# A change to a kernel

A Trainium2 kernel in raw Bass. Each change is traced through the code before it is run; then its result is given, and at the end why.

## The inputs

From the reference program:

~~~python
kernel_name = 'mk_gnn_ffn_d1_gnn_r8_8cf8da'
~~~

The reference program's inputs, by name, type and shape:

~~~text
x: float32 [12500, 256]
src: int32 [200000]
dst: int32 [200000]
L0_gnn_W0_self: float32 [256, 256]
L0_gnn_W0_neigh: float32 [256, 256]
L0_gnn_b0: float32 [256]
L0_gnn_W1_self: float32 [256, 256]
L0_gnn_W1_neigh: float32 [256, 256]
L0_gnn_b1: float32 [256]
L0_gnn_W2_self: float32 [256, 256]
L0_gnn_W2_neigh: float32 [256, 256]
L0_gnn_b2: float32 [256]
L0_ffn_attention_mask: float32 [8, 1, 1, 512]
L0_ffn_wr: float32 [256, 1]
L0_ffn_br: float32 [1]
L0_ffn_w1: float32 [256, 1024]
L0_ffn_b1: float32 [1024]
L0_ffn_w2: float32 [1024, 256]
L0_ffn_b2: float32 [256]
~~~

## The kernel

This version passes the check below. Parts that the changes do not touch are left out, as marked.

~~~python
from contextlib import ExitStack
import numpy as np
import concourse.bass as bass
from concourse import mybir
ALU = mybir.AluOpType
ACT = mybir.ActivationFunctionType
AX = mybir.AxisListType
F32 = mybir.dt.float32
BF16 = mybir.dt.bfloat16
I32 = mybir.dt.int32
P = 128
GROUP = 4
RING = 16
RING_BLOCKS = RING // GROUP
LN_EPS = 1e-5
LAYERS = 3
PEEL = 6
LAST_LOOPED = 96
BATCH = 4
FIN_BUFS = 18
DENSE = 4
CHUNKS_PER_BLOCK = 4
GROUP_NODES = 4
COUNT_COLS = 100
DENSE_AT = 6
COUNT_AT = 4
COUNT_LOOPED = 4
SLOT_GROUPS = 4
COUNT_RING = 4
def gnn_ffn_program(nc, x, src, dst, w_self, w_neigh, b_gnn, wr, br, w1, b1, w2, b2, out):
    N, D = x.shape
    E = src.shape[0]
    H = w1.shape[1]
    KD, KH = D // P, H // P
    NT = -(-N // P)
    TAIL_ROWS = N - (NT - 1) * P
    TILES = -(-E // P)
    TAIL_EDGES = E - (TILES - 1) * P
    BLOCKS = -(-TILES // GROUP)
    TURN_TILES = RING
    HALF_TILES = TURN_TILES // 2
    HALF_BLOCKS = HALF_TILES // GROUP
    PADDED = -(-TILES // TURN_TILES) * TURN_TILES
    PADDED_BLOCKS = PADDED // GROUP
    TURNS_PER_LAYER = PADDED // TURN_TILES
    FULL_TURNS = BLOCKS // RING_BLOCKS
    LAST_BLOCKS = BLOCKS - FULL_TURNS * RING_BLOCKS
    PAIRS = BLOCKS + NT - 1
    CHUNKS = -(-PADDED // P)
    WHOLE = TILES // P
    SELECTED = max(1, N // 2) - 1
    DIGIT = 3
    TRIALS = 2 ** DIGIT - 1
    ROUNDS = (6, 6)
    BATCHES = NT // BATCH + 1
    BLOCK_BITS = BLOCKS.bit_length()
    assert 3 * BLOCK_BITS < 31 and NT % 2 == 0
    assert NT == LAST_LOOPED + 2 and BATCHES % 4 == 1 and RING >= 4 * BATCH and PAIRS % RING_BLOCKS == 0 and FULL_TURNS == TURNS_PER_LAYER - 1
    FFN_ROUNDS = 6
    T0_MAX = FULL_TURNS - 1
    COUNT_GROUPS = DENSE * P // GROUP_NODES
    COUNT_TURNS = COUNT_GROUPS // 8
    COUNT_END = COUNT_AT + COUNT_GROUPS // SLOT_GROUPS
    DENSE_BLOCKS = -(-NT // CHUNKS_PER_BLOCK)
    LOOPED_BLOCKS = DENSE_BLOCKS - 1
    DENSE_LAST = DENSE_AT + LOOPED_BLOCKS
    DENSE_WINDOWS = DENSE_LAST + 1
    REJOINED = DENSE_WINDOWS + 2 * DENSE - 1
    CLEAN = REJOINED + 4
    COUNT_LOOPS = [(COUNT_LOOPED, COUNT_END, 2), (COUNT_END, LAST_LOOPED, 2)]
    assert SLOT_GROUPS == 4 and (COUNT_LOOPED - COUNT_AT) % 2 == 0 and COUNT_LOOPED % 2 == 0 and COUNT_LOOPED >= 4
    TILE_BITS = TILES.bit_length()
    DENSE_LOOPS = [(DENSE_AT, DENSE_LAST, 2), (CLEAN, LAST_LOOPED, 2)]
    LOAD_LOOPS = [(DENSE_AT, DENSE_LAST - 2, 2), (CLEAN, LAST_LOOPED, 2)]
    assert COUNT_COLS == DENSE_BLOCKS * CHUNKS_PER_BLOCK and GROUP_NODES * COUNT_COLS < 512 and DENSE % 4 == 0
    assert LOOPED_BLOCKS % 2 == 0 and CLEAN % 2 == 0 and COUNT_END % 2 == 0 and COUNT_END < LAST_LOOPED
    assert COUNT_GROUPS == P and (NT - 1) % CHUNKS_PER_BLOCK == 1
    assert ROUNDS[0] == FFN_ROUNDS
    FIN_BATCHES = LAST_LOOPED // BATCH
    assert LAST_LOOPED % BATCH == 0 and FIN_BATCHES <= 2 * FIN_BUFS
    assert KD == 2 and NT > LAST_LOOPED + 1 and TAIL_EDGES < P and PADDED_BLOCKS > BLOCKS
    def rows(n):
        return TAIL_ROWS if isinstance(n, int) and n == NT - 1 else P
    table = [nc.dram_tensor(f"table{l}", (N, D), F32).ap() for l in range(LAYERS)]
    idx_dram = nc.dram_tensor("idx_dram", (P, PADDED + TURN_TILES), I32).ap()
    counts_dram = nc.dram_tensor("counts_dram", (DENSE_BLOCKS, P, COUNT_TURNS, CHUNKS_PER_BLOCK * 32), F32).ap()
    yw_dram = nc.dram_tensor("yw_dram", (N, D), F32).ap()
    with ExitStack() as ctx:
        def sb(name, shape, dt=F32):
            return ctx.enter_context(nc.sbuf_tensor(name, shape, dt))
        def psum(name, shape):
            return ctx.enter_context(nc.psum_tensor(name, shape, F32))
        def sem(name):
            return ctx.enter_context(nc.semaphore(name))
# ... lines 95 to 110 left out
        DENSE_A = COUNT_TURNS * CHUNKS_PER_BLOCK * 32
        DENSE_T = CHUNKS_PER_BLOCK * D
# ... lines 113 to 122 left out
        def build_area(cols):
            used[0] += cols
            return dense[:, used[0] - cols:used[0]]
# ... lines 126 to 139 left out
        zeros = sb("zeros", [P, P], BF16)
        ones = sb("ones", [P, P + 2])
        ones_bf = ones[:].bitcast(BF16)
        xb = [sb(f"xb{p}", [P, D]) for p in range(2)]
        feat = [sb(f"feat{p}", [P, D]) for p in range(2)]
        x1 = [sb(f"x1_{p}", [P, D]) for p in range(2)]
        featT = [sb(f"featT{p}", [P, KD, P]) for p in range(2)]
        spare = sb("spare", [P, BATCH * D])
        flag, cand = (sb(name, [P, NT])[:] for name in ("flag", "cand"))
        rest = sb("rest", [P, D])
        hidT = [sb(f"hidT{p}", [P, KH, P]) for p in range(2)]
        w_gnn2 = hidT[0][:].rearrange("p k n -> p (k n)").rearrange("p (k n) -> p k n", k=KD)
        yw = [sb(f"yw{p}", [P, D]) for p in range(2)]
        stats4 = [sb(f"stats4_{p}", [P, BATCH, 6]) for p in range(2)]
        mv4 = [sb(f"mv4_{p}", [P, BATCH, 2]) for p in range(2)]
        sd4 = [sb(f"sd4_{p}", [P, BATCH]) for p in range(2)]
        rstd4 = [sb(f"rstd4_{p}", [P, BATCH]) for p in range(2)]
        shift4 = [sb(f"shift4_{p}", [P, BATCH]) for p in range(2)]
        stats = [sb(f"stats{p}", [P, 6]) for p in range(2)]
        mv = [sb(f"mv{p}", [P, 2]) for p in range(2)]
        sd = [sb(f"sd{p}", [P, 1]) for p in range(2)]
        rstd = [sb(f"rstd{p}", [P, 1]) for p in range(2)]
        eps = sb("eps", [P, 1])
        ends_count = sb("ends_count", [P, 1])[:]
        group_end = sb("group_end", [P, 1])[:]
        deg = sb("deg", [P, 1])
        inv_deg = sb("inv_deg", [P, NT])
        weight = sb("weight", [P, NT])
        fin = [area[:, k * BATCH * D:(k + 1) * BATCH * D].rearrange("p (b d) -> p b d", d=D)
               for area, bufs in ((dense[:], 6), (gath[:].rearrange("p r d -> p (r d)"), 4), (spare[:], 1), (dst_f[:], 1),
                                  (w1_sb.rearrange("p k n -> p (k n)"), 2), (w2_flat, 2),
                                  (hidT[0][:].rearrange("p k n -> p (k n)"), 1),
                                  (hidT[1][:].rearrange("p k n -> p (k n)"), 1))
               for k in range(bufs)]
        FIN_AFTER_SUMS, FIN_AFTER_FFN = 6, 12
        lower_nodes = bias[:, 0, 0:P]
        fin_tail = y32
        assert len(fin) == FIN_BUFS
        part, trial, gains = (stats4[0][:].rearrange("p b s -> p (b s)")[:, k * TRIALS:(k + 1) * TRIALS]
                              for k in range(3))
        sel = inv_deg
        tied_counts = stats4[1][:].rearrange("p b s -> p (b s)")[:, 0:1]
        agg = [psum(f"agg{p}", [P, 512]) for p in range(2)]
        tp = psum("tp", [P, KD, 256])
        hid = psum("hid", [P, 2, 512])
        y0 = psum("y0", [P, 512])
        lo0 = psum("lo0", [P, 512])
        count_ps = psum("count_ps", [P, 512])
        dense_banks = [None, (lo0[:], hid[:, 1, :]), (lo0[:], count_ps[:])]
        dense_ps = [banks and [t[:, h * D:(h + 1) * D] for t in banks for h in range(2)] for banks in dense_banks]
        window_ids = [None if bank is None else [bank[:, p * P:(p + 1) * P] for p in range(2)]
                      for bank in (hid[:, 0, :], count_ps[:], None)]
        yb = [y0[:], hid[:, 0, :]]
        def product_ps(phase, p):
            return y0[:] if phase == 1 else yb[p]
        zT = [hidT[p][:, 0:2 * KD, :] for p in range(2)]
        totals_ps = agg[0][:, 0:TRIALS]
        tied_ps = agg[1][0:NT, 0:1]
        earlier_ps = tp[:, 0, 0:NT]
        hT = hid[:, 1, 0:KD * P].rearrange("p (k n) -> p k n", k=KD)
        FREE_WINDOWS = 48
        at = [FREE_WINDOWS * D]
        def scratch(cols, dt=F32):
            a = resid[:].rearrange("p n d -> p (n d)")[:, at[0]:at[0] + cols]
            at[0] += cols
            return a if dt == F32 else a.bitcast(dt)
        last_dst = scratch(BLOCKS, I32)
        last_win = scratch(BLOCKS, I32)
        last_winf = scratch(BLOCKS)
        before = scratch(BLOCKS)
        edge_i = scratch(2 * CHUNKS * P, I32).rearrange("p (s c e) -> p s c e", s=2, e=P)
        edge_f = scratch(2 * CHUNKS * P).rearrange("p (s c e) -> p s c e", s=2, e=P)
        idx_all = scratch(CHUNKS * P, I32)
        win_cnt = scratch(1)
        win_block = scratch(NT + 2, I32).rearrange("p (j t) -> p j t", t=2)
        shifted = scratch(NT, I32).rearrange("p (t j) -> p t j", t=2)
        assert at[0] <= LAST_LOOPED * D
        consts = sem("consts")
        w_loaded = sem("w_loaded")
        edges_loaded = sem("edges_loaded")
        last_loaded = sem("last_loaded")
        prep = sem("prep")
        bcast_ready = sem("bcast_ready")
        ends_T = sem("ends_T")
        edge_T = sem("edge_T")
        edge_T_copied = sem("edge_T_copied")
        steps_ready = sem("steps_ready")
        idx_stored = sem("idx_stored")
        idx_loaded = [sem(f"idx_loaded{h}") for h in range(2)]
        ids_ready = sem("ids_ready")
        src_loaded = sem("src_loaded")
        src_split = sem("src_split")
        ends_bcast = sem("ends_bcast")
        ends_done = sem("ends_done")
        group_T = sem("group_T")
        groups_ready = sem("groups_ready")
        count_hots = sem("count_hots")
        count_used = sem("count_used")
        count_ready = sem("count_ready")
        count_copied = sem("count_copied")
        counts_stored = sem("counts_stored")
        counts_loaded = [sem(f"counts_loaded{p}") for p in range(2)]
# ... lines 242 to 250 left out
        onehot_ready = sem("onehot_ready")
# ... lines 252 to 286 left out
        gelu_ready = sem("gelu_ready")
# ... lines 288 to 308 left out
        N_CONSTS = 12
        N_WEIGHTS = 16 * (2 * (LAYERS - 1) + LAYERS + 4)
        def upto(phase, n):
            return n + ((phase - 1) * NT + 1)
        def turned(phase, n):
            return n + ((phase - 2) * NT + 1)
        def over_windows(eng, depth, loops, slot):
            at_slot = 0
            for part, (begin, end, unroll) in enumerate(loops):
                for w in range(at_slot, begin):
                    slot(w, w // 2, w % 2, None)
                with eng.Fori(0, (end - begin) // unroll) as i:
                    for j in range(unroll):
                        slot(i * unroll + (begin + j), i * (unroll // 2) + (begin + j) // 2, (begin + j) % 2,
                             (part, i, j))
                at_slot = end
            for w in range(at_slot, NT + depth):
                slot(w, w // 2, w % 2, None)
        def window_of(layer, n, part):
            if layer == 0 or not exists(n):
                return n
            if isinstance(n, int):
                if n < DENSE_WINDOWS:
                    return n + DENSE
                if n < REJOINED:
                    turn, other = divmod(n - DENSE_WINDOWS, 2)
                    return DENSE_WINDOWS + DENSE + turn if other else turn
                return n
            return n + DENSE if part[0] == 0 else n
        def gathered(layer, w):
            return layer == 0 or not isinstance(w, int) or w >= DENSE
        def sub_spans(eng, first, end, parts):
            shift = parts.bit_length() - 1
            cuts = [eng.snap((first * (parts - k) + end * k) >> shift) for k in range(1, parts)]
            return list(zip([first] + cuts, cuts + [end]))
        def pair_spans(eng, first, end, parts):
            shift = parts.bit_length() - 1
            cuts = [eng.snap((first * (parts - k) + end * k) >> shift) if k else first for k in range(parts)]
            cuts = [eng.snap(cut + ((cut + end) & 1)) for cut in cuts]
            return list(zip(cuts, cuts[1:] + [end]))
        def parity(w, p):
            return w % 2 if isinstance(w, int) else p
        def first_block(eng):
            return (eng.value_load(skipped[0:1, 0:1], min_val=0, max_val=T0_MAX),
                    eng.value_load(skipped[0:1, 1:2], min_val=1, max_val=FULL_TURNS))
        def exists(n):
            return not isinstance(n, int) or 0 <= n < NT
        def earlier(half, p, delay):
            return half - (delay - p + 1) // 2
        def col(n):
            return bass.ds(n, 1) if not isinstance(n, int) else slice(n, n + 1)
        def half_of(layer, half, part, w):
            if isinstance(w, int):
                return w // 2
            return half + DENSE // 2 if layer and part[0] == 0 else half
        def window_rows(t, n):
            return t[n * P:n * P + rows(n), :] if isinstance(n, int) else t[bass.ds(n * P, P), :]
        def pair_blocks(eng):
            found = []
            def first_last(w_half, p):
                if p == 0:
                    packed = eng.value_load(win_blocks[0:1, col(w_half)], min_val=0, max_val=2 ** (3 * BLOCK_BITS) - 1)
                    mask = 2 ** BLOCK_BITS - 1
                    found[:] = [eng.snap(value, min_val=0, max_val=BLOCKS - 1) for value in
                                (packed & mask, (packed >> BLOCK_BITS) & mask, packed >> (2 * BLOCK_BITS))]
                return found[p], found[p + 1]
            return first_last
        def count_slot(w, part):
            if isinstance(w, int):
                return w - COUNT_AT if COUNT_AT <= w < COUNT_LOOPED else None
            return part[1] * 2 + (COUNT_LOOPED - COUNT_AT + part[2]) if part[0] == 0 else None
        def groups_of(slot):
            return [slot * SLOT_GROUPS + k for k in range(SLOT_GROUPS)]
        def group_bounds(eng):
            ends = []
            def end_of(value):
                return eng.snap(value, min_val=0, max_val=TILES - 1)
            def bounds_of(slot, first):
                def packed(k):
                    return eng.value_load(group_pairs[0:1, col(slot * 2 + k)], min_val=0, max_val=2 ** (2 * TILE_BITS) - 1)
                if first:
                    ends[:] = [end_of(packed(0) >> TILE_BITS)]
                bounds = []
                for k in range(SLOT_GROUPS // 2):
                    here = packed(k + 1)
                    mid, end = end_of(here & (2 ** TILE_BITS - 1)), end_of(here >> TILE_BITS)
                    bounds += [(ends[0], mid), (mid, end)]
                    ends[:] = [end]
                return bounds
            return bounds_of
        def over_batches(eng, slot, first, last):
            if first == 0:
                for q in range(4):
                    slot(0, q)
                first = 1
            if last > first:
                with eng.Fori(first, min(last, BATCHES // 4)) as turn:
                    for q in range(4):
                        slot(turn, q)
            if last > BATCHES // 4:
                for q in range(4):
                    slot(BATCHES // 4, q)
        def batch(turn, q, delay):
            b = turn * 4 + (q - delay)
            return None if isinstance(b, int) and not 0 <= b < BATCHES else b
        def batch_windows(b):
            n = b * BATCH
            return range(n, NT) if isinstance(b, int) and b == BATCHES - 1 else [n + i for i in range(BATCH)]
        def batch_turn(turn, q, delay, scale):
            return turn * scale + (scale if q >= delay else 0)
        def window_span(t, n):
            return t[bass.ds(n * P, BATCH * P), :].rearrange("(b p) d -> p b d", p=P)
        block = ctx.enter_context(nc.Block())
        @block.sync
        def _(sp):
            def load_x(turn, q):
                b = batch(turn, q, 0)
                if b is None:
                    return
                if not isinstance(turn, int) or turn:
                    sp.wait_ge(x0_loaded[q], turn * 16)
                if isinstance(b, int) and b == BATCHES - 1:
# ... lines 431 to 480 left out
                def relay_turn(it, blocks):
                    for h in range(2):
                        for q in range(h * HALF_BLOCKS, (h + 1) * HALF_BLOCKS):
                            if q < blocks:
                                turns = FULL_TURNS + (q < LAST_BLOCKS)
                                sp.wait_ge(landed[q], it * (16 * GROUP) + landed_base[q < LAST_BLOCKS])
                            sp.sem_inc(rows_ready, 1)
                        sp.dma_start(idx_ring[:, h, :],
                                     idx_dram[:, bass.ds(it * TURN_TILES + (h + 2) * HALF_TILES, HALF_TILES)]
                                     ).then_inc(idx_loaded[h], 16)
# ... lines 491 to 536 left out
                def gather_turn(it, blocks):
                    for h in range(2):
                        pool.wait_ge(idx_loaded[h], it * 16 + idx_base)
                        for q in range(h * HALF_BLOCKS, min((h + 1) * HALF_BLOCKS, blocks)):
                            pool.wait_ge(slots_free, it * RING_BLOCKS + q + free_base)
                            pool.sem_inc(pool_turn, 1)
                            for j in range(q * GROUP, (q + 1) * GROUP):
                                i = j - h * HALF_TILES
                                g.indirect_dma_start(gath[:, j, 0:D], None, table[layer][:, :],
                                                     bass.IndirectOffsetOnAxis(ap=idx_ring[:, h, i:i + 1], axis=0)
                                                     ).then_inc(landed[q], 16)
# ... lines 548 to 555 left out
        def _(pe):
# ... lines 557 to 561 left out
            pe.wait_ge(prep, 3)
            mm(y0[:, 0:BLOCKS - 1], ones[0:1, 0:P], last_winf[0:1, 0:BLOCKS - 1], start=True, stop=True
               ).then_inc(bcast_ready, 1)
            pe.wait_ge(prep, 5)
# ... lines 566 to 573 left out
            def transposes(phase, n, p):
                pe.wait_ge(feat_ready, turned(phase, n))
                if phase == 2 and isinstance(n, int) and n == 0:
                    pe.wait_ge(zT_ready, NT)
                else:
                    pe.wait_ge(featT_ready, upto(phase, n - 1))
                r = rows(n)
                for k in range(KD):
                    last = nc.tensor.transpose(tp[:, k, 0:r], feat[p][0:r, k * P:(k + 1) * P], ident[0:r, 0:r])
                last.then_inc(tp_ready, 1)
            def layer_product(phase, n, p):
                pe.wait_ge(featT_ready, upto(phase, n))
                if phase == 1 and (not isinstance(n, int) or n):
                    pe.wait_ge(self_ready, n)
                elif phase > 1:
                    pe.wait_ge(self_ready, upto(phase, n - 2))
                r = rows(n)
                for k in range(KD):
                    w = w_gnn[:, k, phase, :] if phase < 2 else w_gnn2[:, k, :]
                    last = mm(product_ps(phase, p)[0:r, :], featT[p][:, k, 0:r], w, start=(k == 0), stop=(k == KD - 1))
                last.then_inc(mm_ready, 1)
            def transposes_z(n, p):
                pe.wait_ge(mean_ready, n + 1)
                pe.wait_ge(ln_copied, n + 1)
                if not isinstance(n, int) or n:
                    pe.wait_ge(zT_ready, n)
                r = rows(n)
                for k in range(KD):
                    for h, z in enumerate((feat[p], xb[p])):
                        last = nc.tensor.transpose(tp[:, h, k * P:k * P + r], z[0:r, k * P:(k + 1) * P],
                                                   ident[0:r, 0:r])
                last.then_inc(z_tp_ready, 1)
            def product0(n, p):
                pe.wait_ge(zT_ready, n + 1)
                if not isinstance(n, int) or n:
                    pe.wait_ge(featT_ready, n)
                r = rows(n)
                for m in range(KD):
                    for k in range(2 * KD):
                        h = k // KD
                        last = mm(hT[:, m, 0:r], w_gnn[:, k % KD, 0, h * D + m * P:h * D + (m + 1) * P],
                                  zT[p][:, k, 0:r], start=(k == 0), stop=(k == 2 * KD - 1))
                last.then_inc(hT_ready, 1)
            pe_blocks = pair_blocks(pe)
            def count_ends():
                pe.wait_ge(src_split, 1)
                sums = (TILES - 1 + 511) // 512
                for c in range(sums):
                    cols = min(512, TILES - 1 - c * 512)
                    if c:
                        pe.wait_ge(ends_done, c)
                    mm(count_ps[:, 0:cols], ident[:, P - 1:P].to_broadcast([P, P]), dst_f[:, c * 512:c * 512 + cols],
                       start=True, stop=True).then_inc(ends_bcast, 1)
                pe.wait_ge(ends_done, sums + 1)
                nc.tensor.transpose(count_ps[0:1, 0:P], ends_count, ident[:]).then_inc(group_T, 1)
            def count_group(g, bounds, halved):
                lo, end = bounds
                flags = dict(start=False, skip_group_check=True)
                def count_tile(t, stop):
                    slot = pe.snap((t + g) % COUNT_RING)
                    pe.wait_ge(count_hots, t + g + 1)
                    return mm(count_ps[:, 0:GROUP_NODES * COUNT_COLS], low_hots[:, bass.ds(slot, 1), :],
                              key_hots[:, bass.ds(slot, 1), :], stop=stop, **flags)
                def count_tiles(a, b):
                    with pe.If(a < b):
                        with pe.Fori(a, b) as t:
                            count_tile(t, False).then_inc(count_used, 1)
                def opened():
                    pe.wait_ge(count_copied, g + 2)
                    mm(count_ps[:, 0:1], zeros[:], ones_bf[:, 0:1], start=True, stop=False, skip_group_check=True)
                def closed(begin):
                    count_tiles(begin, end)
                    count_tile(end, True).then_inc(count_ready, 1)
                def whole():
                    opened()
                    closed(lo)
# ... lines 650 to 652 left out
                def first_half():
                    opened()
                    count_tiles(lo, mid)
                return [first_half, lambda: closed(mid)]
            def dense_block(layer, k, p, last_block=False):
# ... lines 658 to 664 left out
                for c in range(2 if last_block else CHUNKS_PER_BLOCK):
                    if c == CHUNKS_PER_BLOCK // 2:
                        yield
                    r = TAIL_ROWS if last_block and c == 1 else P
                    for w in range(DENSE):
                        ends = last_block and c == 1
                        last = mm(dense_ps[layer][w], counts[p][0:r, w * P:(w + 1) * P, c], node_rows[p][0:r, c, :],
                                  start=False, stop=ends, skip_group_check=True)
                last.then_inc(dense_done, 1)
            def dense_step(layer, s, p, part):
                if isinstance(s, int):
                    if s == DENSE_AT - 1:
                        for t in dense_banks[layer]:
                            mm(t[:, 0:1], zeros[:], ones_bf[:, 0:1], start=True, stop=False, skip_group_check=True)
                    elif s == DENSE_LAST:
                        yield from dense_block(layer, LOOPED_BLOCKS, 0, last_block=True)
                    elif DENSE_AT <= s < DENSE_LAST:
                        yield from dense_block(layer, s - DENSE_AT, (s - DENSE_AT) % 2)
                elif part[0] == 0:
                    yield from dense_block(layer, s - DENSE_AT, part[2])
            def aggregate(layer, n, half, p, part, between=()):
# ... lines 686 to 698 left out
                while parts < len(between) + 1:
                    parts *= 2
                if layer == 2 and (not isinstance(n, int) or n >= 2):
                    pe.wait_ge(o_ready, n - 1)
                elif layer == 2:
                    pe.wait_ge(feat_ready, turned(2, NT - 2 + n))
                elif layer == 1 and (not isinstance(n, int) or n >= 2):
                    pe.wait_ge(feat_ready, turned(2, n - 2))
                elif layer == 1:
                    pe.wait_ge(mean_ready, NT - 2 + n + 1)
                elif not isinstance(n, int) or n >= 2:
                    pe.wait_ge(mean_ready, n - 1)
                cols = D + 1 if layer == 0 else D
# ... lines 712 to 714 left out
                def block_products(b, slot, last_block=False):
                    base = pe.snap((b % RING_BLOCKS) * GROUP)
                    pe.wait_ge(onehot_ready, b + w + pe_base[layer][0])
                    pe.wait_ge(rows_ready, b + pe_base[layer][1])
                    for j in range(GROUP):
                        tile_rows = gath[:, bass.ds(base, GROUP), :][:, j:j + 1, 0:cols]
                        flags = ends if last_block and j == GROUP - 1 else free
                        last = mm(agg[p][:, 0:cols], onehot[:, slot * GROUP + j, :], tile_rows, start=False, **flags)
                    return last
# ... lines 724 to 740 left out
            pe_base = [(1, 1)] + [[pe.snap(pe_left * (RING_BLOCKS * layer) + (layer * (blocks - RING_BLOCKS * FULL_TURNS) + 1))
                                   for blocks in (PAIRS - DENSE, PADDED_BLOCKS)] for layer in range(1, LAYERS)]
            pe_groups = group_bounds(pe)
            def slot_layer0(w, half, p, part):
# ... lines 745 to 752 left out
                if isinstance(w, int) and w == COUNT_AT - 2:
                    pieces = [count_ends]
                elif slot is not None:
                    halved = isinstance(w, int) and w == COUNT_AT
                    steps = [count_group(g, b, halved) for g, b in
                             zip(groups_of(slot), pe_groups(slot, w == COUNT_AT if part is None else part[2] == 0))]
                    opening, *pieces = [piece for pair in steps for piece in pair]
                    opening()
# ... lines 761 to 778 left out
            def ffn_up(n, p):
                pe.wait_ge(featT_ready, upto(3, n))
                if not isinstance(n, int) or n:
                    pe.wait_ge(gelu_ready, n)
                r = rows(n)
                for j in range(KH):
                    for k in range(KD):
                        last = mm(hid[:, j // 4, (j % 4) * P:(j % 4) * P + r], w1_sb[:, k, j * P:(j + 1) * P],
                                  featT[p][:, k, 0:r], start=(k == 0), stop=(k == KD - 1))
                last.then_inc(f1_ready, 1)
            def ffn_down(n, p):
                pe.wait_ge(gelu_ready, n + 1)
                if not isinstance(n, int) or n:
                    pe.wait_ge(yw_ready, n)
                r = rows(n)
                for j in range(KH):
                    last = mm(y0[0:r, 0:D], hidT[p][:, j, 0:r], w2_sb[:, j, :], start=(j == 0), stop=(j == KH - 1))
                last.then_inc(y_ready, 1)
            pe.wait_ge(w1_loaded, 32)
            pe.wait_ge(self_ready, upto(2, NT - 1))
            def slot_ffn(w, half, p, part):
                def up():
                    if exists(w - 3):
                        ffn_up(w - 3, 1 - p)
# ... lines 803 to 817 left out
            def total(i):
                pe.wait_ge(part_ready, i + 1)
                mm(totals_ps, ones[:, 0:P], part, start=True, stop=True).then_inc(total_ready, 1)
# ... lines 821 to 843 left out
        def _(dve):
# ... lines 845 to 853 left out
            def statistics(turn, q):
                b, p = batch(turn, q, 0), q % 2
                if b is None:
                    return
                done = turn * 4 + (q + 1)
# ... lines 859 to 869 left out
            def normalise4(turn, q):
                b, p = batch(turn, q, 1), 1 - q % 2
                if b is None:
                    return
                done = turn * 4 + q
                dve.wait_ge(sd4_ready, done)
                cols = len(batch_windows(b))
                if not isinstance(b, int) or b >= 2:
                    dve.wait_ge(ln_ready, turn * 4 + (q - 2))
                v.reciprocal(rstd4[p][:, 0:cols], sd4[p][:, 0:cols]).then_inc(rstd4_ready, 1)
# ... lines 880 to 883 left out
            def slot_phase0(turn, q):
                statistics(turn, q)
                normalise4(turn, q)
            PREP_TURN = 1
# ... lines 888 to 894 left out
            dve.wait_ge(bcast_ready, 1)
            v.tensor_scalar(before[:, 0:BLOCKS - 1], y0[:, 0:BLOCKS - 1], iota_col[:, 0:1], None,
                            ALU.is_le).then_inc(prep, 1)
            dve.wait_ge(prep, 4)
# ... lines 899 to 906 left out
            def copy_chunk(c, at_c, cols):
                dve.wait_ge(edge_T, c * 2 + 1)
                v.tensor_copy(idx_all[:, bass.ds(at_c, cols)], yb[0][:, 0:cols]).then_inc(edge_T_copied, 1)
                dve.wait_ge(edge_T, c * 2 + 2)
                v.tensor_copy(dst_f[:, bass.ds(at_c, cols)], yb[1][:, 0:cols]).then_inc(edge_T_copied, 1)
# ... lines 912 to 923 left out
            v.tensor_tensor(shifted[0:1, 0, :], shifted[0:1, 0, :], shifted[0:1, 1, :],
                            ALU.bitwise_or).then_inc(prep, 1)
            dve.wait_ge(prep, 12)
            v.tensor_tensor(win_blocks[0:1, :], shifted[0:1, 0, :], win_block[0:1, 0:half, 0],
                            ALU.bitwise_or).then_inc(prep, 1)
            RING_BITS = RING_BLOCKS.bit_length() - 1
            v.tensor_scalar(skipped[0:1, 0:1], win_block[0:1, DENSE // 2, 0:1], RING_BITS, None,
                            ALU.arith_shift_right).then_inc(prep, 1)
            dve.wait_ge(prep, 14)
            v.tensor_scalar(skipped[0:1, 0:1], skipped[0:1, 0:1], T0_MAX, None, ALU.min).then_inc(prep, 1)
            dve.wait_ge(prep, 15)
            v.tensor_scalar(skipped[0:1, 1:2], skipped[0:1, 0:1], -1, FULL_TURNS, ALU.mult, ALU.add).then_inc(prep, 1)
            dve.wait_ge(prep, 16)
            dve.sem_inc(steps_ready, 1)
            dve_t0, dve_left = first_block(dve)
            dve_base = [3] + [dve.snap(dve_left * (RING_BLOCKS * layer) + (RING_BLOCKS * layer + 3))
                              for layer in range(1, LAYERS)]
            v.memset(resid[:, LAST_LOOPED:NT, :], 0.0).then_inc(pad_ready, 1)
            dve.wait_ge(pad_ready, 1)
            over_batches(dve, slot_phase0, PREP_TURN, BATCHES)
            dve.wait_ge(w_loaded, N_WEIGHTS)
            dve.wait_ge(ln_ready, BATCHES)
            def x_stats(phase, n, half, p, src_tile):
                v.bn_stats(stats[p][0:rows(n), :], src_tile).then_inc(stats_ready, 1)
                dve.wait_ge(stats_ready, n + 1)
                dve.sem_inc(dve_turn, 1)
                v.bn_aggr(mv[p][0:rows(n), :], stats[p][0:rows(n), :]).then_inc(mv_ready, 1)
            def normalise(phase, n, p, src_tile):
                r = rows(n)
                at_n = n + 1
                dve.wait_ge(sd_ready, at_n)
                v.reciprocal(rstd[p][0:r, :], sd[p][0:r, :]).then_inc(rstd_ready, 1)
                dve.wait_ge(rstd_ready, at_n)
                dve.wait_ge(tp_ready, turned(phase, n - 2))
                v.tensor_scalar(feat[p][0:r, :], src_tile, mv[p][0:r, 0:1], rstd[p][0:r, 0:1],
                                ALU.subtract, ALU.mult).then_inc(feat_ready, 1)
            def self_part(phase, n, p, part):
                r, w = rows(n), window_of(phase - 1, n, part)
                dve.wait_ge(mm_ready, upto(phase, n))
                dve.wait_ge(y_copied, upto(phase, n))
                v.tensor_tensor(resid[0:r, col(w), :], product_ps(phase, p)[0:r, D:2 * D], bias[0:r, phase - 1, :],
                                ALU.add).then_inc(self_ready, 1)
            dve_blocks = pair_blocks(dve)
            def onehots(layer, n, half, p, part, between=()):
                w = window_of(layer, n, part)
                if not gathered(layer, w):
                    return
                first, shared = dve_blocks(half_of(layer, half, part, w), parity(w, p))
                if layer and isinstance(n, int) and n == 0:
                    first = dve.snap(dve_t0 * RING_BLOCKS)
                ids = window_ids[layer] and window_ids[layer][p]
                if ids is not None:
                    v.tensor_scalar(ids, iota_row[:], window_base[:, col(w)], None, ALU.add).then_inc(ids_ready, 1)
                    dve.wait_ge(ids_ready, w + ((NT - DENSE) * layer + 1))
                    dve.sem_inc(dve_turn, 1)
                def block_onehots(b, slot, looped=False):
                    tiles = nc.s_assert_within(
                        dve.snap(b * GROUP), 0, (BLOCKS - 1) * GROUP,
                        skip_runtime_bounds_check_because="blocks are counted from the sorted edges, below BLOCKS")
                    if looped:
                        dve.wait_ge(slots_free, b + dve_base[layer])
                        dve.sem_inc(dve_turn, 1)
                    hots = onehot[:, slot * GROUP:(slot + 1) * GROUP, :]
                    if ids is not None:
                        v.tensor_tensor(hots, ids.unsqueeze(1).to_broadcast([P, GROUP, P]),
                                        dst_f[:, bass.ds(tiles, GROUP)].unsqueeze(2).to_broadcast([P, GROUP, P]),
                                        ALU.is_equal).then_inc(onehot_ready, 1)
                        return
                    for j in range(GROUP):
                        last = v.tensor_scalar(hots[:, j, :], iota_row[:],
                                               window_base[:, col(w)], dst_f[:, bass.ds(tiles, GROUP)][:, j:j + 1],
                                               ALU.add, ALU.is_equal)
                    last.then_inc(onehot_ready, 1)
                spans = pair_spans(dve, first, shared, len(between) + 1)
                with dve.If(first < spans[0][0]):
                    block_onehots(first, 2 + p)
                for k, (begin, end) in enumerate(spans):
                    if k:
                        between[k - 1]()
                    with dve.If(begin < end):
                        with dve.Fori(begin, end, 2) as b:
                            for slot in range(2):
                                block_onehots(b + slot, slot, looped=True)
                block_onehots(shared, 4 + p)
            def mean_done(n, p):
                r = rows(n)
                dve.wait_ge(agg_ready, n + 1)
                v.tensor_scalar(deg[0:r, :], agg[p][0:r, D:D + 1], 1.0, None, ALU.max).then_inc(deg_ready, 1)
                dve.wait_ge(deg_ready, n + 1)
                v.reciprocal(inv_deg[0:r, col(n)], deg[0:r, :]).then_inc(inv_ready, 1)
                dve.wait_ge(inv_ready, n + 1)
                if not isinstance(n, int) or n >= 2:
                    dve.wait_ge(z_tp_ready, n - 1)
                v.tensor_scalar(feat[p][0:r, :], agg[p][0:r, 0:D], inv_deg[0:r, col(n)], None, ALU.mult
                                ).then_inc(mean_ready, 1)
            def aggregate_done(layer, n, p, part):
                r, w = rows(n), window_of(layer, n, part)
                dve.wait_ge(agg_ready, n + (layer * NT + 1))
                o = feat[p] if layer < 2 else rest
                if layer == 1 and (not isinstance(n, int) or n >= 2):
                    dve.wait_ge(tp_ready, turned(2, n - 2))
                elif layer == 1:
                    dve.wait_ge(z_tp_ready, NT)
                sums = agg[p][0:r, 0:D] if gathered(layer, w) else dense_ps[layer][w][0:r, :]
                v.scalar_tensor_tensor(out=o[0:r, :], in0=sums, scalar=inv_deg[0:r, col(w)], in1=resid[0:r, col(w), :],
                                       op0=ALU.mult, op1=ALU.add).then_inc(feat_ready if layer < 2 else o_ready, 1)
            dve_groups = group_bounds(dve)
            def split_sources():
# ... lines 1032 to 1048 left out
                for c in range(sums):
                    cols = min(512, TILES - 1 - c * 512)
                    dve.wait_ge(ends_bcast, c + 1)
                    v.tensor_scalar(ends_before[:, c * 512:c * 512 + cols], count_ps[:, 0:cols], group_end, None,
                                    ALU.is_lt).then_inc(ends_done, 1)
                dve.wait_ge(ends_done, sums)
                v.tensor_reduce(ends_count, ends_before[:, 0:TILES - 1], AX.X, ALU.add).then_inc(ends_done, 1)
                dve.wait_ge(group_T, 1)
                v.tensor_copy(group_tiles[0:1, :, :].rearrange("p g t -> p (g t)"), count_ps[0:1, 0:COUNT_GROUPS]
                              ).then_inc(groups_ready, 1)
                dve.wait_ge(groups_ready, 8)
# ... lines 1060 to 1068 left out
                def tile_onehots(t):
                    slot = dve.snap((t + g) % COUNT_RING)
                    tile = nc.s_assert_within(
                        dve.snap(t), 0, TILES - 1,
                        skip_runtime_bounds_check_because="tiles are counted from the sorted edges, below TILES")
                    dve.wait_ge(count_used, t + 2)
                    dve.sem_inc(dve_turn, 1)
                    v.tensor_scalar(low_hots[:, bass.ds(slot, 1), :], iota_row[:].unsqueeze(1),
                                    src_low[:, bass.ds(tile, 1)], None, ALU.is_equal)
                    v.tensor_scalar(key_hots[:, bass.ds(slot, 1), :], iota_keys.unsqueeze(1),
                                    group_base[:, col(g)], src_key[:, bass.ds(tile, 1)],
                                    ALU.add, ALU.is_equal).then_inc(count_hots, 1)
                def rest_onehots(begin):
                    with dve.Fori(begin, end + 1) as t:
                        tile_onehots(t)
                def whole():
                    dve.wait_ge(count_copied, g + 1)
                    dve.sem_inc(dve_turn, 1)
                    rest_onehots(lo)
# ... lines 1088 to 1090 left out
                def first_half():
                    dve.wait_ge(count_copied, g + 1)
                    dve.sem_inc(dve_turn, 1)
                    with dve.If(lo < mid):
                        with dve.Fori(lo, mid) as t:
                            tile_onehots(t)
                return [first_half, lambda: rest_onehots(mid)]
            def slot_layer0(w, half, p, part):
                pieces = []
                slot = count_slot(w, part)
                if isinstance(w, int) and w == COUNT_AT - 2:
                    pieces = [split_sources]
                elif slot is not None:
                    halved = isinstance(w, int) and w == COUNT_AT
                    steps = [count_onehots(g, b, halved) for g, b in
                             zip(groups_of(slot), dve_groups(slot, w == COUNT_AT if part is None else part[2] == 0))]
                    opening, *pieces = [piece for pair in steps for piece in pair]
                    opening()
# ... lines 1109 to 1117 left out
            def slot_layer1(w, half, p, part):
                if exists(w):
                    onehots(1, w, half, p, part)
                if exists(w - 1):
                    aggregate_done(1, w - 1, 1 - p, part)
                if exists(w - 3):
                    self_part(2, w - 3, 1 - p, part)
            over_windows(dve, 3, DENSE_LOOPS, slot_layer1)
            dve.wait_ge(self_ready, NT * 2)
            def ffn_result(n, half, p, part=None):
                r, w = rows(n), window_of(2, n, part)
                dve.wait_ge(y_ready, n + 1)
                if not isinstance(n, int) or n >= 2:
                    dve.wait_ge(yw_stored[p], half * 16)
                v.tensor_tensor(yw[p][0:r, :], y0[0:r, 0:D], b2_sb[0:r, :], ALU.add).then_inc(ysum_ready, 1)
                dve.wait_ge(weight_ready, n + 1)
                dve.wait_ge(ysum_ready, n + 1)
                v.tensor_scalar(yw[p][0:r, :], yw[p][0:r, :], weight[0:r, col(w)], None,
                                ALU.mult).then_inc(yw_ready, 1)
            def slot_ffn(w, half, p, part):
                if exists(w):
                    onehots(2, w, half, p, part)
                if exists(w - 1):
                    n, q = w - 1, 1 - p
                    r, wn = rows(n), window_of(2, w - 1, part)
                    if not isinstance(n, int) or n:
                        dve.wait_ge(route_ready, n)
                    if not isinstance(n, int) or n >= 2:
                        dve.wait_ge(base_ready, n - 1)
                    aggregate_done(2, n, q, part)
# ... lines 1148 to 1172 left out
            def link(ins, base=0):
                count[0] += 1
                ins.then_inc(sel_step, 1)
                dve.wait_ge(sel_step, base + count[0])
# ... lines 1177 to 1192 left out
            def total_of(done):
                v.tensor_reduce(part[:, 0:1], flag, AX.X, ALU.add).then_inc(part_ready, 1)
                dve.wait_ge(total_ready, done + 1)
            def search(rounds, beside=None):
# ... lines 1197 to 1199 left out
                PER_ROUND = 6
                def one_round(i, base):
                    link(v.tensor_scalar(trial, iota_row[:, 1:TRIALS + 1], step, thr, ALU.mult, ALU.add), base)
                    link(v.tensor_tensor(flags, cand.unsqueeze(1).to_broadcast([P, TRIALS, NT]),
                                         trial.unsqueeze(2).to_broadcast([P, TRIALS, NT]), ALU.is_ge), base)
                    v.tensor_reduce(part, flags, AX.X, ALU.add).then_inc(part_ready, 1)
                    dve.wait_ge(total_ready, i + (done + 1))
                    link(v.tensor_scalar(gains, totals_ps, wanted, step, ALU.is_ge, ALU.mult), base)
                    link(v.tensor_reduce(gain, gains, AX.X, ALU.add), base)
                    link(v.tensor_tensor(thr, thr, gain, ALU.add), base)
                    link(v.tensor_scalar(step, step, 1.0 / 2 ** DIGIT, None, ALU.mult), base)
# ... lines 1211 to 1264 left out
        def _(act):
            a = nc.scalar
            act.wait_ge(consts, N_CONSTS)
            def std_dev(phase, n, p):
                r = rows(n)
                act.wait_ge(mv_ready, n + 1)
                a.activation(sd[p][0:r, :], mv[p][0:r, 1:2], ACT.Sqrt, bias=eps[0:r, 0:1]).then_inc(sd_ready, 1)
            def copy_transposed(phase, n, p):
                r = rows(n)
                act.wait_ge(tp_ready, turned(phase, n))
                if phase == 3 and (not isinstance(n, int) or n >= 2):
                    act.wait_ge(y_ready, n - 1)
                elif phase == 3:
                    act.wait_ge(mm_ready, NT * 2)
                else:
                    act.wait_ge(mm_ready, upto(phase, n - 2))
                func = ACT.Relu if phase == 2 else ACT.Copy
                a.activation(featT[p][:, :, 0:r], tp[:, :, 0:r], func).then_inc(featT_ready, 1)
            def copy_product(phase, n, half, p):
                r = rows(n)
                act.wait_ge(mm_ready, upto(phase, n))
                if phase > 1 or not isinstance(n, int) or n >= 2:
                    act.wait_ge(stored[p], half * 16 + 16 * (phase - 1) * (NT // 2))
                a.copy(y32[p][0:r, :], product_ps(phase, p)[0:r, 0:D]).then_inc(y_copied, 1)
            def store_rows(phase, n, p, part):
                r, w = rows(n), window_of(phase - 1, n, part)
                act.wait_ge(y_copied, upto(phase, n))
                act.dma_start(window_rows(table[phase], w), y32[p][0:r, :]).then_inc(stored[p], 16)
            def copy_counts(j):
                def one(g):
                    act.wait_ge(count_ready, g + 1)
                    act.sem_inc(act_turn, 1)
                    a.copy(stage[:, :, j * GROUP_NODES:(j + 1) * GROUP_NODES, :].rearrange("p k n c -> p n k c"),
                           count_ps[:, 0:GROUP_NODES * COUNT_COLS].rearrange(
                               "p (n k c) -> p n k c", n=GROUP_NODES, c=CHUNKS_PER_BLOCK)).then_inc(count_copied, 1)
                return one
            def store_counts(turn):
                act.wait_ge(count_copied, turn * 8 + 10)
                act.dma_start(counts_dram[:, :, bass.ds(turn, 1), :].rearrange("c l o x -> l (c o) x"),
                              stage.rearrange("p k n c -> p k (n c)")).then_inc(counts_stored, 16)
# ... lines 1305 to 1323 left out
            def load_step(layer, s, part):
                if isinstance(s, int):
                    k = s - (DENSE_AT - 1)
                    if 0 <= k <= LOOPED_BLOCKS:
                        load_dense(layer, k, k % 2, k == LOOPED_BLOCKS)
                elif part[0] == 0:
                    load_dense(layer, s - (DENSE_AT - 1), (part[2] + 1) % 2)
            def slot_phase0(turn, q):
                b, p = batch(turn, q, 0), q % 2
                if b is not None:
                    cols = len(batch_windows(b))
                    act.wait_ge(mv4_ready, turn * 4 + (q + 1))
                    a.activation(sd4[p][:, 0:cols], mv4[p][:, 0:cols, 1], ACT.Sqrt, bias=eps[:, 0:1]
                                 ).then_inc(sd4_ready, 1)
                b = batch(turn, q, 1)
                if b is not None:
                    cols, k, p = len(batch_windows(b)), (q - 1) % 4, 1 - q % 2
                    act.wait_ge(shift4_ready, turn * 4 + q)
# ... lines 1342 to 1354 left out
            def copy_rows(n, p):
                if not isinstance(n, int) or n >= 2:
                    act.wait_ge(z_tp_ready, n - 1)
                a.copy(xb[p][0:rows(n), :], resid[0:rows(n), col(n), :].rearrange("p n d -> p (n d)")
                       ).then_inc(ln_copied, 1)
            def copy_zT(n, p):
                r = rows(n)
                act.wait_ge(z_tp_ready, n + 1)
                if not isinstance(n, int) or n >= 2:
                    act.wait_ge(hT_ready, n - 1)
                a.copy(zT[p][:, :, 0:r], tp[:].rearrange("p h (k n) -> p (h k) n", n=P)[:, :, 0:r]
                       ).then_inc(zT_ready, 1)
            def relu0(n, p):
                r = rows(n)
                act.wait_ge(hT_ready, n + 1)
                if not isinstance(n, int) or n >= 2:
                    act.wait_ge(mm_ready, upto(1, n - 2))
                for m in range(KD):
                    last = a.activation(featT[p][:, m, 0:r], hT[:, m, 0:r], ACT.Relu, bias=bias0[:, m:m + 1])
                last.then_inc(featT_ready, 1)
            def slot_layer0(w, half, p, part):
# ... lines 1376 to 1383 left out
                slot = count_slot(w, part)
                if slot is not None:
                    odd = (w - COUNT_AT) % 2 if isinstance(w, int) else part[2]
                    turn = slot // 2 if isinstance(w, int) else part[1] + (COUNT_LOOPED - COUNT_AT) // 2
# ... lines 1388 to 1391 left out
                if exists(w - 4):
                    store_rows(1, w - 4, p, part)
                if slot is not None and odd:
                    store_counts(turn)
            act.sem_inc(counts_stored, 16)
# ... lines 1397 to 1407 left out
            def slot_layer1(w, half, p, part):
                load_step(1, w, part)
                if exists(w - 2):
                    copy_transposed(2, w - 2, p)
                if exists(w - 3):
                    copy_product(2, w - 3, earlier(half, p, 3), 1 - p)
                    store_rows(2, w - 3, 1 - p, part)
            over_windows(act, 3, LOAD_LOOPS, slot_layer1)
            def gelu(n, p):
                r = rows(n)
                act.wait_ge(f1_ready, n + 1)
                if not isinstance(n, int) or n >= 2:
                    act.wait_ge(y_ready, n - 1)
                for j in range(KH):
                    last = a.activation(hidT[p][:, j, 0:r], hid[:, j // 4, (j % 4) * P:(j % 4) * P + r],
                                        ACT.Gelu_apprx_tanh, bias=b1_sb[:, j:j + 1])
                last.then_inc(gelu_ready, 1)
# ... lines 1425 to 1427 left out
            def slot_ffn(w, half, p, part):
                load_step(2, w, part)
                if exists(w):
                    if not isinstance(w, int) or w >= 2:
                        act.wait_ge(x1_ready, w - 1)
                    act.dma_start(xb[p][0:rows(w), :], window_rows(x, window_of(2, w, part))).then_inc(x_loaded[p], 16)
# ... lines 1434 to 1451 left out
def kernel(x, src, dst, L0_gnn_W0_self, L0_gnn_W0_neigh, L0_gnn_b0, L0_gnn_W1_self, L0_gnn_W1_neigh, L0_gnn_b1,
# ... lines 1453 to 1458 left out
    def give(name, a):
        a = np.ascontiguousarray(a)
        arrays[name] = a
        return nc.dram_tensor(name, a.shape, mybir.dt.from_np(a.dtype), kind="ExternalInput").ap()
    out = nc.dram_tensor("out", x.shape, F32, kind="ExternalOutput").ap()
# ... lines 1464 to 1473 left out
~~~

## The check

Each version is built for the chip and then run in the instruction-level simulator with its race detector on. The run must end, and the outputs must be finite and agree with the reference within bounds. A version can fail by a data race, a semaphore race, a deadlock, NaN or inf, wrong values, a read of memory that it has not written, or a refusal by the build. The simulator fills memory that was never written with NaN and refuses most reads of bytes that still belong to an earlier tile.

## Change 1, to the kernel above

~~~diff
--- before.py
+++ after.py
@@ -188,7 +188,7 @@
         dense_banks = [None, (lo0[:], hid[:, 1, :]), (lo0[:], count_ps[:])]
         dense_ps = [banks and [t[:, h * D:(h + 1) * D] for t in banks for h in range(2)] for banks in dense_banks]
         window_ids = [None if bank is None else [bank[:, p * P:(p + 1) * P] for p in range(2)]
-                      for bank in (hid[:, 0, :], count_ps[:], None)]
+                      for bank in (hid[:, 0, :], count_ps[:], y0[:, D:2 * D])]
         yb = [y0[:], hid[:, 0, :]]
         def product_ps(phase, p):
             return y0[:] if phase == 1 else yb[p]
~~~

### Trace

1. The diff has one hunk: `window_ids[2]` goes from `None` to `y0[:, D:2 * D]`, split into two 128-column halves. With D = 256, parity 0 takes y0 columns 256..383 and parity 1 takes columns 384..511. It touches PSUM bank y0, and through `if ids is not None` in `onehots` it touches `ids_ready`, `dve_turn`, and the instruction form that builds layer 2's one-hots.

2. Shapes and legality. `bank[:, p * P:(p + 1) * P]` on a 256-column view gives [128, 128] fp32. It starts at byte 1024 or 1536 of a 2 KiB bank, so it is in bounds. `v.tensor_scalar(ids, iota_row[:], window_base..., ALU.add)` writes 4-byte elements to PSUM. The following `v.tensor_tensor(hots, ids..., dst_f...)` has one input in PSUM and one in SBUF, within the limit of one PSUM tensor input. The operands are legal.

3. Does the `ids_ready` count still hold in layer 2? Layer 0 gives 98 increments (NT = 98). Layer 1 adds one for each gathered window 4..97, so 94, for a total of 192. In layer 2 at n = 0, `window_of` gives w = 4. The increment makes 193, and the wait asks for 4 + 94 * 2 + 1 = 193. A middle window, w = 50, has 192 + 47 = 239 against 50 + 189 = 239. The last, w = 97, has 286 against 286. The count is exact, and the ids write is complete before its readers.

4. Is `onehot_ready` changed? Either form increments once per block, so PE's `b + w + pe_base[layer][0]` is unaffected. The buffers `2 + p`, `slot` and `4 + p` are unchanged too. The extra `dve.sem_inc(dve_turn, 1)` feeds a semaphore for which no printed line waits.

5. Who else uses y0 when layer 2 begins? Phase 2 products use `yb[p]`, so y0 for even windows. ACT reads them in `copy_product`, and DVE's `self_part` waits for `y_copied` and reads them. DVE runs `dve.wait_ge(self_ready, NT * 2)` before layer 2. The first ids write is therefore behind every phase 2 use of y0.

6. Inside layer 2, `ffn_down(n, p)` writes `y0[0:r, 0:D]` with `start=True`, the same bank over all partitions. The column ranges are disjoint: 0..255 against 256..511. The start flag clears written-bits, not data, and ids are never accumulated onto, so values would survive in terms of bytes.

7. Disjoint columns do not settle the bank, however. The Trainium skill's PSUM page says a TensorE write and a VectorE read or write in one bank and quadrant at the same time is a collision, even at disjoint columns. Is every ids access ordered against `ffn_down`?

8. PE's waits in `ffn_down(n)` are `gelu_ready >= n + 1` and `yw_ready >= n`. The second orders it after `ffn_result(n - 1)`, which has read y0. Neither mentions ids or one-hots. For n = 0 only the gelu wait stands. GELU of window n depends on `ffn_up(n)`, which is fed from windows several slots older than the one DVE is encoding.

9. DVE's waits in layer 2's `onehots` are `ids_ready` (its own) and `slots_free` for looped blocks. The ids write has no wait of its own. DVE waits for `y_ready` only in `ffn_result`. A middle trip shows it: at slot w = 50, DVE starts `onehots(2, 50, ...)`, writes ids in y0 and then reads them once per block through the last, `block_onehots(shared, 4 + p)`. Meanwhile `ffn_result` of an older window m - 1 has released PE, so `ffn_down(m)` may stream its eight matmuls per output into the same bank.

10. Could position in PE's queue close it? The placement of `ffn_down` in PE's `slot_ffn` is left out, as is part of `aggregate`. The visible signature has `between=()` and a `parts` count made from it, and `up` is a nested function of `slot_ffn`, so FFN pieces appear designed to run between spans of a window's blocks. A piece there precedes the matmuls that wait for the later one-hots, while DVE is free to build those from ids. If `ffn_down` came after the whole aggregation instead, DVE could still have entered the next window's `onehots` unless its own `ffn_result` stood in between. That part remains unseen.

11. Layers 0 and 1 use hid's first half and count_ps. In layer 2 `ffn_up` writes both hid halves, and count_ps holds dense sums, so y0 carries `ffn_down` for every window. The new tenant shares a bank that PE writes throughout the phase.

12. Forecast: counts, shapes and values close. The first fault expected is a PSUM bank conflict in y0 between PE's `ffn_down` and DVE's ids accesses, which no printed wait orders. The residual doubt is the unseen placement of `ffn_down`.

Verdict before the run: it fails with a data race (chance of passing: 15 in 100).

### Result

The version failed with a data race.

~~~text
PsumBankConflict: PSUM bank conflict (core 0): PE WRITE(y0) and the earlier DVE READ(y0) both use PSUM bank 5, partitions 0-31, and nothing orders them: the earlier instruction is DVE instruction #2953 and engine PE is only synchronized with DVE instructions through #2946.
Prior Instruction I-20702 : DVE TensorTensor out=[dt.float32@onehot_set:[[3072, 128], [1, 512]]] in=[dt.float32@y0_set+256:[[512, 128], [0, 4], [1, 128]], dt.float32@dst_f_set:R[DVE_tmp_20707][[1568, 128], [1, 4], [0, 128]]] op=AluOpType.is_equal  update:S[onehot_ready]++1
Current Instruction I-10337 :  PE Matmult wait:S[gelu_ready]>=1 out=[dt.float32@y0_set:[[512, 128], [1, 256]]] in=[dt.float32@w2_sb_set:[[2048, 128], [1, 256]], dt.float32@hidT0_set:[[1024, 128], [1, 128]]] start_tensor_calc=True stop_tensor_calc=False tile_size=(128, 128) tile_position=(0, 0) 
~~~

## Trying a fix

Step 9 found this: the DVE TensorTensor read of `y0_set+256` is an ids read, and PE's Matmult into y0, after `gelu_ready` >= 1, is `ffn_down(0)`; both use bank 5. Layer 2's ids need storage outside PSUM; `bias[:, 1, :]` is last read in phase 2.

~~~diff
--- before.py
+++ after.py
@@ -189,5 +189,5 @@
         dense_ps = [banks and [t[:, h * D:(h + 1) * D] for t in banks for h in range(2)] for banks in dense_banks]
         window_ids = [None if bank is None else [bank[:, p * P:(p + 1) * P] for p in range(2)]
-                      for bank in (hid[:, 0, :], count_ps[:], y0[:, D:2 * D])]
+                      for bank in (hid[:, 0, :], count_ps[:], bias[:, 1, :])]
         yb = [y0[:], hid[:, 0, :]]
         def product_ps(phase, p):
~~~

SBUF ids leave y0 to the FFN, and the 256 bias columns hold both halves without new space. The wait for `self_ready` at `NT * 2` orders every phase 2 bias read first. Before a half is rewritten two slots later, `aggregate_done` has waited for the products that used its one-hots. The `ids_ready` counts stay exact. The risk is a left-out line that reuses row 1 of bias, or a second hidden fault; the printed alias, `lower_nodes`, takes row 0 only. Chance of passing: 82 in 100.

The patched version passed the check.

The pass confirms that `ffn_down` no longer meets an ids access in `y0`, and that no left-out line's use of row 1 of `bias` trips the check; the patched version was not run on a chip. The patch cures the fault and adds no wait. The declaration of `bias` is left out, so its free row is read from `self_part`. Given up is PSUM as the place for layer 2's ids.

## Why change 1 failed

The deciding rule starts from the Trainium skill's PSUM page: no two engines may access one bank and quadrant at the same time, so disjoint columns do not help; the checker reports such a pair when nothing orders the two accesses.

In the original kernel `window_ids[2]` was `None`, so layer 2's one-hots read only SBUF.

A chip would be exposed as well: if the read and write overlap, the page reports `PSUM_COLLISION`, status 1004 and wrong read data. Whether they overlap on silicon was not measured.

The trace in hindsight. The forecast was right. Step 7 decided it by refusing disjoint columns as protection, and step 8 noted that for n = 0 "only the gelu wait stands". The counts of step 3 recompute, and the patched version keeps them, since it changes only where the ids lie.

Step 10 rested on the left-out body of `slot_ffn` and on a guess about `between`. The result settles its doubt for the first trip only: queue position did not order that pair. Step 9's middle trip at w = 50 was not reached, since the check stopped at the first pair. The trace named no second fault, and the run of the patched version showed none.

To carry over. When scratch data moves into spare columns of a PSUM bank, check that every access is ordered against the other engines' accesses to any column of that bank in the same quadrants, starting with first trips where a guarded wait such as `yw_ready` is skipped.
